# A change to a kernel

A Trainium2 kernel in raw Bass. Each change is traced through the code before it is run; then its result is given, and at the end why.

## The inputs

The reference program's inputs, by name, type and shape:

~~~text
x: float32 [64, 64, 128]
ctx_1024: float32 [64, 64, 128]
g_xattn: float32 [2]
g_ffn: float32 [2]
L0_xattn_Wq: float32 [128, 128]
L0_xattn_Wk: float32 [128, 128]
L0_xattn_Wv: float32 [128, 128]
L0_xattn_Wo: float32 [128, 128]
L0_ffn_ln1_w: float32 [2, 128]
L0_ffn_ln1_b: float32 [2, 128]
L0_ffn_ln2_w: float32 [2, 128]
L0_ffn_ln2_b: float32 [2, 128]
L0_ffn_wq: float32 [2, 128, 128]
L0_ffn_wk: float32 [2, 128, 128]
L0_ffn_wv: float32 [2, 128, 128]
L0_ffn_wo: float32 [2, 128, 128]
L0_ffn_bq: float32 [2, 128]
L0_ffn_bk: float32 [2, 128]
L0_ffn_bv: float32 [2, 128]
L0_ffn_bo: float32 [2, 128]
L0_ffn_gate_w: float32 [2, 128, 8]
L0_ffn_gate_b: float32 [2, 8]
L0_ffn_e_w1: float32 [2, 8, 128, 512]
L0_ffn_e_b1: float32 [2, 8, 512]
L0_ffn_e_w2: float32 [2, 8, 512, 128]
L0_ffn_e_b2: float32 [2, 8, 128]
L1_xattn_Wi_w: float32 [8, 384]
L1_xattn_Wi_b: float32 [8]
L1_xattn_Wf_w: float32 [8, 384]
L1_xattn_Wf_b: float32 [8]
L1_xattn_gn_w: float32 [128]
L1_xattn_gn_b: float32 [128]
L1_ffn_weight_int8: int8 [128, 128]
L1_ffn_weight_scale: float32 [128, 1]
L1_ffn_bias: float32 [128]
~~~

## The kernel

This version passes the check below. Parts that the changes do not touch are left out, as marked.

~~~python
from contextlib import ExitStack
import concourse.bass as bass
from concourse import mybir
P = 128
NSEQ, SEQ, D = 64, 64, 128
TOK = NSEQ * SEQ
NT = TOK // P
SPT = P // SEQ
HEADS, HD = 16, 8
MH, MHD = 8, 16
NE, DFF = 8, 512
CH = DFF // P
BLK = 512
NB = TOK // BLK
# ... lines 15 to 20 left out
NCH = 4
# ... lines 22 to 140 left out
def build(nc, A, out):
    with ExitStack() as ctx:
# ... lines 143 to 197 left out
        before = sb("before", [NSEQ, NSEQ])
# ... lines 199 to 234 left out
        xw8 = work[:, :].rearrange("p (b n) -> p b n", b=NB)
# ... lines 236 to 319 left out
        ps_s = psum("ps_s", 1024)
# ... lines 321 to 336 left out
        rows_ps rows_added
        xg_tr cg_tr xg_sb cg_sb gates_ps gates_sb gate_link gexp_ready gln_ready
        csum_ps gi_ready lsig_ready gate_step at_ps mt_ps nm_ready a_ready d_ready ctil_ready qcopy_ready col_ready sum_ready cent_ready sqsum_ready gained emd_ready
        vb16_ready gn_link square_ready gve_ready gstd_ready nbias_ready late_loaded x0_loaded x1_loaded x2_loaded x3_loaded inner_ready row_done stats_done first_done second_done biased fin_link qb_ready amax_ready amrow_ps
        scale_ps scale_ready q8_ready q8t_ps q8t_ready acc8_ready o1_ready o3_ready xb_ready xd_ready
        ctx0_loaded ctx1_loaded out_stored """
        S = {n: sem(n) for n in names.split()}
# ... lines 344 to 376 left out
        FIN = NCH
        XD = (NB - ACT_GROUPS) * SUB
# ... lines 379 to 423 left out
        def _(sp):
# ... lines 425 to 491 left out
            sp.wait_ge(S["rows_ps"], NB)
# ... lines 493 to 508 left out
        def _(pool):
# ... lines 510 to 653 left out
            pool.wait_ge(S["pre_sb"], 2 * NB)
# ... lines 655 to 670 left out
            pool.wait_ge(S["cg_sb"], NB)
            pool.wait_ge(S["xg_sb"], NB)
# ... lines 673 to 689 left out
        def _(act):
# ... lines 691 to 770 left out
            def seq_affine(g):
                act.wait_ge(S["pre_tr"], NB + g + 1)
# ... lines 773 to 796 left out
            for g in range(NB):
# ... lines 798 to 837 left out
            for g in range(NB):
                seq_affine(g)
                if g + 2 < NB:
# ... lines 841 to 879 left out
            for g in range(1, NB - 2):
                x_copy(g)
            softplus(0)
            x_copy(NB - 2)
            x_copy(NB - 1)
# ... lines 885 to 928 left out
        def _(pe):
# ... lines 930 to 938 left out
            def keep_streaming(n):
                for _ in range(n):
                    mm(ps_s[:, 0:512], identb[:, :], causal[:, :, :].rearrange("p a b -> p (a b)"))
# ... lines 942 to 1040 left out
            def seq_transpose(g):
                pe.wait_ge(S["xn_ready"], PRE1 + (g + 1) * SUB)
                seen(pe, S["pre_sb"], NB + g - 1)
# ... lines 1044 to 1088 left out
            for g in range(NB + 1):
                if g < NB:
# ... lines 1091 to 1094 left out
            for k in range(PIECES):
                invert(k)
                if k >= PIECES // 4:
                    keep_streaming(3 if k < PIECES - 1 else 14)
            pipeline(pe, [(1, turn_transpose, XBUFS), (3, turn_second, XBUFS), (1, turn_hidden)], NTURN)
            pipeline(pe, [step for step in attention(1, 1, SELF1) if step])
            def context_group(g):
                pe.wait_ge(ctx_loaded[g // (NB // 2)], 8 * NT + 16)
                seen(pe, S["cg_sb"], g - 1)
                for q in range(SUB):
                    i = nc.tensor.transpose((ps_o, ps_v)[g % 2][:, q * P:(q + 1) * P], tile(ctx_rows, g * SUB + q), ident[:, :])
                i.then_inc(S["cg_tr"], 1)
            def gate_product(t, src, part):
                a = 512 * (t // HALF) + 16 * (t % HALF)
                return mm(ps_t[:, a:a + 16 + PAD], src, wg_wide[:, part, :], False, True)
            def context_gates(g):
                pe.wait_ge(S["cg_sb"], g + 1)
                for t in range(g * SUB, (g + 1) * SUB):
                    gate_product(t, tile(ctx_t, t), 1)
            pe.wait_ge(S["y_ready"], ATT[1] + NT)
            context_group(0)
            pe.wait_ge(S["x_updated"], UPD[1] + NT)
            context_group(1)
            context_group(2)
            for g in range(NB):
                seq_transpose(g)
                if g + 3 < NB:
                    context_group(g + 3)
            pe.wait_ge(S["hmean_ready"], NB)
            mm(ps_a[0:NSEQ, 0:NE], hmean[:, :], gatew[:, 1, :]).then_inc(S["seqlog_ready"], 1)
            pe.wait_ge(S["route_link"], ROUTE_AT(1, ROUTE_COUNTS))
            mm(ps_a[0:NSEQ, 0:NE], before[:, :], counts[:, :])
            mm(ps_a[:, NE:2 * NE], ones_seq[:, :], counts[:, :]).then_inc(S["place_ps"], 1)
            pe.wait_ge(S["route_link"], ROUTE_AT(1, ROUTE_LINKS[1]))
            nc.tensor.transpose(ps_o[0:NE, 0:NSEQ], cw[0:NSEQ, 0, :], ident[0:NSEQ, 0:NSEQ]
                                ).then_inc(S["place_ps"], 1)
            pe.wait_ge(S["place_link"], 1)
            mm(ps_x[:, 2 * PLACES:2 * PLACES + NSEQ], b2w[:, :], cw_t[:, :]).then_inc(S["place_ps"], 1)
            pe.wait_ge(S["place_link"], PLACE_TABLES)
            for v in range(2):
                for k in range(2):
                    i = mm(ps_x[:, v * PLACES:(v + 1) * PLACES], ones_seq[:, :], at_place[:, v, k, :],
                           k == 0, k == 1)
            i.then_inc(S["place_ps"], 1)
            def quad_hidden(t, par):
                pe.wait_ge(S["hs_ready"], t + 1)
                pe.wait_ge(S["w1s_ready"], t + 1)
                for c in range(CH):
                    i = mm((ps_s, ps_t)[par][:, c * QN:(c + 1) * QN], w1s[:, par, c * P:(c + 1) * P], hs[:, par, :])
                i.then_inc(S["quad_hid"], 1)
            def quad_second(t, par):
                pe.wait_ge(S["quad_gelu"], t + 1)
                pe.wait_ge(S["w2s_ready"], t + 1)
                seen(pe, S["quad_added"], t - 1)
                for c in range(CH):
                    i = mm((ps_o, ps_v)[par][:, 0:QN], w2s[:, par, c * D:(c + 1) * D], gels[:, par, c * QN:(c + 1) * QN],
                           c == 0, c == CH - 1)
                i.then_inc(S["quad_out"], 1)
            keep_streaming(14)
            pe.wait_ge(S["tables_ready"], 1)
            pipeline(pe, [(3, quad_second), (1, quad_hidden)], NQUAD, 2)
            wide = HALF + PAD // 16
            for g in range(2):
                mm(ps_t[:, 512 * g:512 * g + wide * 16].rearrange("p (t n) -> p t n", n=16), ones_row[:, :],
                   rows[:, R_GI:R_GI + 16].unsqueeze(1).to_broadcast([1, wide, 16]), True, False)
            pe.wait_ge(S["quad_added"], NQUAD)
            for b in range(NB):
                seen(pe, S["rows_added"], b - 1)
                for k in range(SUB):
                    c = (b * SUB + k) * P
                    i = nc.tensor.transpose(ps_s3[:, b % 2, k * P:(k + 1) * P], inner[:, c:c + P], ident[:, :])
                i.then_inc(S["rows_ps"], 1)
                context_gates(b)
            def x_group(g):
                if g < ACT_GROUPS:
                    pe.wait_ge(S["xn_ready"], MLSTM + (g + 1) * SUB)
                else:
                    pe.wait_ge(S["xd_ready"], (g + 1 - ACT_GROUPS) * SUB)
                seen(pe, S["xg_sb"], g - 1)
                for q in range(SUB):
                    i = nc.tensor.transpose((ps_x, ps_a)[g % 2][:, q * P:(q + 1) * P], xw8[:, g, q * P:(q + 1) * P],
                                            ident[:, :])
                i.then_inc(S["xg_tr"], 1)
            def x_gates(g):
                pe.wait_ge(S["xg_sb"], g + 1)
# ... lines 1180 to 1185 stand in the diff
                return a[:, g * HALF:(g + 1) * HALF, :].rearrange("p t h -> p (t h)")
            def turn_inputs(g):
                pe.wait_ge(S["gi_ready"], g + 1)
                nc.tensor.transpose(ps_o[:, g * P:(g + 1) * P], flat(gates_i, g), ident[:, :]).then_inc(S["at_ps"], 1)
            def turn_forgets(g):
                pe.wait_ge(S["lsig_ready"], g + 1)
                nc.tensor.transpose(ps_v[:, g * P:(g + 1) * P], flat(lsig, g), ident[:, :]).then_inc(S["csum_ps"], 1)
            def turn_maxes(g):
                pe.wait_ge(S["nm_ready"], g + 1)
                nc.tensor.transpose(ps_v[:, (2 + g) * P:(3 + g) * P], nm_t[:, g, :], ident[:, :]).then_inc(S["mt_ps"], 1)
            for g in range(NB):
                if g == NB - 3:
                    turn_inputs(0)
                if g == NB - 2:
                    turn_forgets(0)
                i = x_gates(g)
                if g == NB // 2 - 1:
                    i.then_inc(S["gates_ps"], 1)
                if g + 2 < NB:
                    x_group(g + 2)
            i.then_inc(S["gates_ps"], 1)
            turn_inputs(1)
# ... lines 1208 to 1213 stand in the diff
                seen(pe, S["d_ready"], t - 1)
                mm(ps_t[:, par * 512:(par + 1) * 512], lhs_all[0:ROWS_IN, bass.ds(t * P, P)],
                   rhs_all[0:ROWS_IN, bass.ds(t, 1), :].rearrange("p a n -> p (a n)")).then_inc(S["a_ready"], 1)
            def scores16(t, par):
                pe.wait_ge(S["qcopy_ready"], t + 1)
                pe.wait_ge(S["kbd_ready"], ATT["m"] + t + 1)
                seen(pe, S["ctil_ready"], t - 1)
                pe.sem_inc(S["scores_begun"], 1)
                for s in range(SPT):
                    for r in range(2):
                        h_ = slice(64 * r, 64 * r + 64)
                        i = mm((ps_s3, ps_xa3)[par][64 * s:64 * s + 64, r, 0:4 * SEQ], qts[h_, par, s * SEQ:(s + 1) * SEQ],
                               km16[h_, par, s, :, :].rearrange("p h k -> p (h k)"))
                i.then_inc(S["scores_ready"], 1)
                if isinstance(t, int) and t == 0:
                    turn_maxes(1)
            def weigh16(t, par, slot):
                if isinstance(t, int) and t == 1:
                    pe.wait_ge(S["emd_ready"], 1)
                pe.wait_ge(S["ctil_ready"], t + 1)
                pe.wait_ge(S["vb16_ready"], t + 1)
                seen(pe, S["cent_ready"], t - 1)
                pe.sem_inc(S["scores_begun"], 1)
                for h in range(MH):
                    for s in range(SPT):
                        r = slice(64 * s, 64 * s + 64)
                        a = h * (MHD + 1)
# ... lines 1241 to 1250 stand in the diff
                for v in range(QT):
                    i = nc.tensor.transpose(q8ps[par][:, v * P:(v + 1) * P], q8[:, par, v * P:(v + 1) * P], identb[:, :])
                i.then_inc(S["q8t_ps"], 1)
            def q8_product(t, par):
                pe.wait_ge(S["q8t_ready"], t + 1)
                seen(pe, S["o1_ready"], t - 1)
                for v in range(QT):
                    i = mm((ps_o, ps_v)[par][:, v * D:(v + 1) * D], q8t[:, par, v * P:(v + 1) * P], w8t[:, :])
                i.then_inc(S["acc8_ready"], 1)
            pe.wait_ge(S["fin_link"], FIN + 3)
            pipeline(pe, [(4, q8_product), (2, q8_transpose)], NT // QT)
        @block.vector
        def _(dve):
            V = nc.vector
            def sums_step(src, need=None, base=0, done="bn_done"):
                def sums(t, par):
                    if need:
                        dve.wait_ge(S[need], base + t + 1)
                    V.bn_stats(stats[:, bass.ds(t, 1), :].rearrange("p a s -> p (a s)"), tile(src, t)
                               ).then_inc(S[done], 1)
                return sums
            def row_means(k, need, a=0, b=NT, twice=False, done="bn_done"):
                k -= NGROUP if k >= CH_PRE1 else 0
                n = [STAT_LINKS * k]
                def link(i):
                    n[0] += 1
                    i.then_inc(S["stat_link"], 1)
                    dve.wait_ge(S["stat_link"], n[0])
                c = slice(a, b)
                dve.wait_ge(S[done], need)
                even, odd = stats[:, c, 1], stats[:, c, 4]
                link(V.tensor_tensor(half_gap[:, c], even, odd, ALU.subtract))
                link(V.tensor_tensor(mean[:, c], even, odd, ALU.add))
                link(V.tensor_scalar(mean[:, c], mean[:, c], 0.5, None, ALU.mult))
                link(V.scalar_tensor_tensor(half_gap[:, c], half_gap[:, c], 0.25, half_gap[:, c], ALU.mult, ALU.mult))
                link(V.tensor_tensor(var[:, c], stats[:, c, 2], stats[:, c, 5], ALU.add))
                link(V.scalar_tensor_tensor(var[:, c], var[:, c], 1.0 / D, half_gap[:, c], ALU.mult, ALU.add))
                if twice:
                    V.tensor_scalar(vares[:, 1, c], var[:, c], 1.0 + EPS, EPS * EPS, ALU.mult, ALU.add)
                V.tensor_scalar(vares[:, 0, c], var[:, c], EPS, None, ALU.add).then_inc(S["vare_ready"], 1)
                assert n[0] == STAT_LINKS * (k + 1)
            def row_rstd(k, a=0, b=NT, twice=False, bias=False):
                n_, c = (2 if twice else 1), slice(a, b)
                dve.wait_ge(S["std_ready"], k + 1)
                V.reciprocal(rstds[:, 0:n_, c], stds[:, 0:n_, c]).then_inc(S["rstd_ready"], 1)
                dve.wait_ge(S["rstd_ready"], k + 1)
                if twice or bias:
                    V.scalar_tensor_tensor(nbias[:, c], mean[:, c], -1.0, rstd[:, c], ALU.mult, ALU.mult
                                           ).then_inc(S["nbias_ready"], 1)
            def row_stats(k, need):
                row_means(k, need)
                row_rstd(k)
            def norm_step(src, base, tb, scale):
                def fn(t, par):
                    if isinstance(t, int):
                        seen(dve, S["xt_ready"], TB[tb] + t - 1)
                    V.tensor_scalar(xn[:, par, :], tile(src, t), mean[:, bass.ds(t, 1)], scale[:, bass.ds(t, 1)],
                                    ALU.subtract, ALU.mult).then_inc(S["xn_ready"], 1)
                return fn
            def shift_step(base):
                def fn(t, par):
                    dve.wait_ge(S["scores_ready"], ATT[base] + t + 1)
                    s3 = ps_s[:, :].rearrange("p (h k) -> p h k", k=SEQ)
                    V.tensor_reduce(rowmax[:, par, :], s3, AXX, ALU.max).then_inc(S["max_ready"], 1)
                    dve.wait_ge(S["max_ready"], ATT[base] + t + 1)
                    V.tensor_tensor(shifted[:, par, :].rearrange("p (h k) -> p h k", k=SEQ), s3,
                                    rowmax[:, par, :].unsqueeze(2).to_broadcast([P, HEADS, SEQ]), ALU.subtract
                                    ).then_inc(S["shifted_ready"], 1)
                return fn
            def y_step(base):
                def fn(t, par):
                    dve.wait_ge(S["o_ready"], ATT[base] + t + 1)
                    o3_ = ps_o[:, 0:HEADS * (HD + 1)].rearrange("p (h d) -> p h d", h=HEADS)
                    V.reciprocal(recip[:, par, :].unsqueeze(2), o3_[:, :, HD:HD + 1]).then_inc(S["recip_ready"], 1)
                    dve.wait_ge(S["recip_ready"], ATT[base] + t + 1)
                    V.tensor_tensor(y[:, par, :].rearrange("p (h d) -> p h d", h=HEADS), o3_[:, :, 0:HD],
                                    recip[:, par, :].unsqueeze(2).to_broadcast([P, HEADS, HD]), ALU.mult
                                    ).then_inc(S["y_ready"], 1)
                return fn
            def add_step(base, dst, scale):
# ... lines 1331 to 1380 left out
            def seq_norm(g):
                if g >= 2:
                    dve.wait_ge(S["pre_tr"], NB + g - 1)
# ... lines 1384 to 1387 left out
            def seq_sum(g):
                dve.wait_ge(S["pre_sb"], NB + g + 1)
# ... lines 1390 to 1392 left out
            def top_step():
                dve.wait_ge(S["logits_ps"], NB)
# ... lines 1395 to 1493 left out
            for g in range(NB):
# ... lines 1495 to 1529 left out
            for g in range(NB + 2):
                if g < NB:
# ... lines 1532 to 1596 left out
            def add_rows(b):
                dve.wait_ge(S["rows_ps"], b + 1)
                c = slice(b * BLK, (b + 1) * BLK)
                V.scalar_tensor_tensor(x_res[:, c], ps_s3[:, b % 2, :], tg[:, 2:3], x_res[:, c], ALU.mult, ALU.add
                                       ).then_inc(S["rows_added"], 1)
            def block_sums(b):
                dve.wait_ge(S["rows_added"], b + 1)
# ... lines 1604 to 1618 left out
            for b in range(1, NB // 2 + 1):
# ... lines 1620 to 1622 left out
            add_rows(NB // 2 + 1)
            block_sums(NB // 2)
            row_rstd(CH_M0, 0, NT // 2, False, True)
            for b in range(NB // 2 + 2, NB):
                add_rows(b)
                block_sums(b - 1)
            block_sums(NB - 1)
# ... lines 1630 to 1632 left out
            for g in range(ACT_GROUPS + 1, NB):
# ... lines 1634 to 1707 left out
            def head_norms():
# ... lines 1709 to 1740 left out
                dve.wait_ge(S["xb_ready"], NB)
# ... lines 1742 to 1752 left out
            def largest(q):
                dve.wait_ge(S["xn_ready"], NORM1 + min((q + 1) * CHT, NT - DVE_LAST))
                V.tensor_reduce(ends[:, q:q + 1], inner[:, q * CHT * D:(q + 1) * CHT * D], AXX, ALU.max,
                                apply_absolute_value=True).then_inc(S["fin_link"], 1)
# ... lines 1757 to 1765 left out
            dve.wait_ge(S["fin_link"], FIN)
            V.tensor_reduce(amax[:, :], ends[:, :], AXX, ALU.max).then_inc(S["amax_ready"], 1)
            dve.wait_ge(S["amrow_ps"], 1)
            V.tensor_reduce(am1[:, 1:2], ps_a[0:1, 0:P], AXX, ALU.max).then_inc(S["fin_link"], 1)
            dve.wait_ge(S["fin_link"], FIN + 1)
            V.tensor_scalar(am1[:, 0:1], am1[:, 1:2], 1.0 / 127.0, EPS, ALU.mult, ALU.max).then_inc(S["scale_ready"], 1)
            dve.wait_ge(S["scale_ps"], 1)
            V.reciprocal(xscale[:, 1:2], ps_v[:, 0:1]).then_inc(S["fin_link"], 1)
            V.tensor_copy(xscale[:, 0:1], ps_v[:, 0:1]).then_inc(S["fin_link"], 1)
            dve.wait_ge(S["fin_link"], FIN + 3)
# ... lines 1776 to 1810 left out
~~~

## The check

Each version is built for the chip and then run in the instruction-level simulator with its race detector on. The run must end, and the outputs must be finite and agree with the reference within bounds. A version can fail by a data race, a semaphore race, a deadlock, NaN or inf, wrong values, a read of memory that it has not written, or a refusal by the build. The simulator fills memory that was never written with NaN and refuses most reads of bytes that still belong to an earlier tile.

## Change 1, to the kernel above

~~~diff
--- before.py
+++ after.py
@@ -1180,6 +1180,7 @@
                 for t in range(g * SUB, (g + 1) * SUB):
                     i = gate_product(t, tile(h_t, t), 0)
                 return i
+            keep_streaming(5)
             x_group(0)
             x_group(1)
             def flat(a, g):
@@ -1208,6 +1209,7 @@
             turn_maxes(0)
             keep_streaming(12)
             turn_forgets(1)
+            keep_streaming(9)
             def decay_step(t, par):
                 if isinstance(t, int) and t in (0, 7):
                     pe.wait_ge(am_spread[t // 7], STORED[2 + t // 7] + 16 * SPREADS)
@@ -1241,10 +1243,13 @@
                         i = mm((ps_o, ps_v)[par][r, a:a + VCOLS], ctil[r, par, h * SEQ:(h + 1) * SEQ], v17[r, slot, a:a + VCOLS])
                 i.then_inc(S["o_ready"], 1)
             pipeline(pe, [(3, weigh16, DUPS), (0, decay_step), (1, scores16)], unroll=8)
+            pe.wait_ge(S["fin_link"], FIN - 2)
+            keep_streaming(10)
             pe.wait_ge(S["amax_ready"], 1)
             nc.tensor.transpose(ps_a[0:1, 0:P], amax[:, :], ident[:, :]).then_inc(S["amrow_ps"], 1)
             pe.wait_ge(S["scale_ready"], 1)
             mm(ps_v[:, 0:1], ones_row[:, :], am1[:, 0:1]).then_inc(S["scale_ps"], 1)
+            keep_streaming(3)
             def q8_transpose(t, par):
                 pe.wait_ge(S["q8_ready"], t + 1)
                 seen(pe, S["q8t_ready"], t - 1)
~~~

### Trace

1. The diff, hunk by hunk.
 - Hunk 1: `keep_streaming(5)` before `x_group(0)`. It is five matmuls into `ps_s[:, 0:512]`, from `identb` and `causal`, with no wait or increment.
 - Hunk 2: `keep_streaming(9)` after `turn_forgets(1)`, with the same target.
 - Hunk 3: `pe.wait_ge(S["fin_link"], FIN - 2)` and `keep_streaming(10)` after the mLSTM pipeline; then `keep_streaming(3)` after the `scale_ps` matmul. Again the target is `ps_s[:, 0:512]`.

2. Target bytes. `ps_s = psum("ps_s", 1024)`. With fp32 columns this is 4096 bytes per partition, two banks of 2 KiB, and `ps_s[:, 0:512]` is the first bank. `ps_s3[:, b % 2, k * P:(k + 1) * P]` runs k to 3, so 512 columns per half. The definition of `ps_s3` is left out, but its name, the index of 2 and the width fit two halves of `ps_s`. So even b uses bank 0, which is the streaming target. Operands: the same helper already runs earlier with these sources, so `identb` and `causal` have been filled and the matmul is a legal one.

3. Hunk 1, what stands before it on PE. The row loop is `seen(pe, S["rows_added"], b - 1)`, four transposes into half b % 2, `then_inc(S["rows_ps"], 1)`, `context_gates(b)`. `seen` is not printed; for two buffers its argument b - 1 fits a wait for count b - 1, meaning blocks 0 to b - 2 have been read.
 - b=0, 1: no real wait; halves 0 and 1.
 - b=4: `rows_added` >= 3, blocks 0 to 2 read; half 0 is rewritten, last used by block 2. Correct.
 - b=6: >= 5, blocks 0 to 4 read; half 0.
 - b=7: >= 6, blocks 0 to 5 read; half 1.

4. Who reads half 0 last? DVE: `dve.wait_ge(S["rows_ps"], b + 1)`, then `V.scalar_tensor_tensor(x_res[:, c], ps_s3[:, b % 2, :], ...)` with `rows_added` incremented on completion. Block 6 is read by `add_rows(6)`, which raises `rows_added` to 7. Does any PE wait between the transposes of block 6 and the new matmuls demand 7? The wait at b=7 demands only 6. `context_gates(7)` waits for `cg_sb` >= 8, and the transposes behind that copy were issued during the sequence phase, long before the row loop. The copying code is left out, yet no printed line ties it to `rows_added`. Then come only definitions, then `keep_streaming(5)`.

5. Does the next wait help? `x_group(0)` waits `xn_ready` >= MLSTM + 4, but it stands after the new line, and it concerns group 0. A later wait cannot hold back matmuls already issued.

6. DVE timing by hand. `add_rows(5)` raises `rows_added` to 6 and frees PE for block 7. DVE then runs `block_sums(4)` and `row_rstd(CH_M0, ...)`, which itself waits for `std_ready`, and only then `add_rows(6)`. Meanwhile PE needs four transposes and four small gate products before it overwrites bank 0. The read of block 6 can thus run beside, or after, the overwrite. The Trainium skill states that engines are independent without a semaphore, and that TensorE writing and VectorE reading one bank and quadrant at once is a collision. The access pair is unordered; the values of block 6 are also at stake.

7. Hunk 2. Before it, `x_group(7)` waits for `xd_ready` >= XD, and `x_gates` for `xg_sb`; normalised blocks come after the row additions, so `add_rows(7)` is behind. `keep_streaming(12)` sits there already. The next writer of half 0 is `scores16(0)` on the same engine, and matmuls complete in program order. This hunk closes.

8. Hunk 3. The last `weigh16` waits for `ctil_ready` at its full count, so the scores in `ps_s3` have been consumed as far as printed lines show. FIN = 4, so the wait is for 2; `largest(q)` increments are DVE's and need `xn_ready`, not PE's later `amrow_ps`, so no printed cycle appears. The target of `q8ps` is left out; its writes follow on PE itself.

9. Weighing. Hunks 2 and 3 close on the printed lines. In hunk 1 the last wait on `rows_added` covers blocks 0 to 5, while bank 0 still holds block 6. The forecast is an unordered PE write against the DVE read in `add_rows(6)`, reported as a data race before any output is compared.

Verdict before the run: it fails with a data race (chance of passing: 6 in 100).

### Result

The version failed with a data race.

~~~text
PsumBankConflict: PSUM bank conflict (core 0): DVE READ(ps_s) and the earlier PE WRITE(ps_s) both use PSUM bank 0, partitions 0-31, and nothing orders them: the earlier instruction is PE instruction #5117 and engine DVE is only synchronized with PE instructions through #5100.
Prior Instruction I-6966 :  PE Matmult out=[dt.float32@ps_s_set:[[1024, 128], [1, 512]]] in=[dt.bfloat16@causal_set:[[512, 128], [1, 512]], dt.bfloat16@identb_set:[[128, 128], [1, 128]]] start_tensor_calc=True stop_tensor_calc=True tile_size=(128, 128) tile_position=(0, 0) 
Current Instruction I-10651 : DVE TensorScalarPtr wait:S[rows_ps]>=7 out=[dt.float32@x_res_set+3072:[[4096, 128], [1, 512]]] in=[dt.float32@ps_s_set:[[1024, 128], [1, 512]], dt.float32@tg_set+2:[[4, 128], [1, 1]], dt.float32@x_res_set+3072:[[4096, 128], [1, 512]]] op0=AluOpType.mult reverse0=False op1=AluOpType.add reverse1=False apply_transpose=False is_tensor_scalar_addr=False is_scalar_tensor_tensor=True is_tensor_tensor_scan=False negate_second_output=False  update:S[rows_added]++1
~~~

## Trying a fix

Step 4 found this: `rows_ps>=7` and `x_res_set+3072` (6 * 512) identify `add_rows(6)`; the earlier bank-0 `Matmult` belongs to `keep_streaming(5)`. Before it, PE must wait for `rows_added` >= NB - 1, the count at which block 6 has been read.

~~~diff
--- before.py
+++ after.py
@@ -1181,4 +1181,5 @@
                     i = gate_product(t, tile(h_t, t), 0)
                 return i
+            pe.wait_ge(S["rows_added"], NB - 1)
             keep_streaming(5)
             x_group(0)
~~~

Count 7 follows the read of block 6, the last in bank 0; block 7 lies in bank 1. `add_rows(6)` needs transposes already issued, and its printed path does not need `x_group(0)`, so a deadlock is unlikely. The eighth increment follows the counted ones on DVE, as at the existing `seen` waits. The left-out ACT lines and the later streaming hunks could still hide a fault. Chance of passing: 86 in 100.

The patched version passed the check.

The pass shows that the added wait removes the reported race, and its count is the smallest that covers the read of block 6; the patched version was not run on a chip. The wait also holds `x_group(0)`, which writes `ps_x` and needs no order behind block 6, so it and the five matmuls give up overlap with `add_rows(6)`. "PE must wait" is too strong: streaming later, behind `x_group(7)`, would likely do too. The deadlock estimate leaned on left-out lines. Hunks 2 and 3 passed with the rest, not alone.

## Why change 1 failed

The rule is the PSUM page's in the Trainium skill: a TensorE write and a VectorE read of one bank and quadrant need a semaphore between them. On a chip the collision can raise an error and return wrong data, and an overwrite that lands first spoils block 6. Before the change, PE next wrote this bank in `keep_streaming(12)`, behind `x_group(7)`'s wait for `xd_ready`, which likely follows the row additions.

The trace in hindsight. The forecast was right, and steps 3 to 6 decided it and hold. Step 3 took the meaning of `seen` from its argument and the two buffers, since its body is left out; the message agrees with that reading. Step 4's `context_gates(7)` rested on a left-out copy, and the message bears out that it gives no order here.

Step 9 said that hunks 2 and 3 close on the printed lines, which is too strong: steps 7 and 8 rest partly on left-out lines (`xd_ready`, `ctil_ready`, `q8ps`). The patched version keeps both hunks and passes in the simulator.

To carry over. When a new write is added to a buffer that a rotation also uses, check that it is ordered behind the last reader of that part and, in PSUM, behind any access, read or write, by another engine to the same bank and quadrant. The rotation's own final wait can leave the last blocks unread, here blocks 6 and 7.
